# A change to a kernel

A Trainium2 kernel in raw Bass. Each change is traced through the code before it is run; then its result is given, and at the end why.

## The kernel

This version passes the check below. Parts that the changes do not touch are left out, as marked.

~~~python
from contextlib import ExitStack
import numpy as np
import concourse.bass as bass
from concourse import mybir
ALU = mybir.AluOpType
ACT = mybir.ActivationFunctionType
F32 = mybir.dt.float32
BF16 = mybir.dt.bfloat16
F16 = mybir.dt.float16
I32 = mybir.dt.int32
U32 = mybir.dt.uint32
B = 16
# ... lines 13 to 17 left out
L = PATCHES + TXT
T = B * L
H = 192
HC = H // 2
I, N, R, KC, NL = 384, 16, 48, 4, 16
IT = I // 128
# ... lines 24 to 26 left out
UNITS = B * NL
BANK = 512
YW = IT * L // 2
# ... lines 30 to 36 stand in the diff
CAP = -(-T // E_N * 2)
FE, FS = 768, 384
EF, SF = FE // 128, FS // 128
CH = 8
CW = T // CH
TS = 108
TPL = L // TS
TPC = CW // TS
SL = CAP // TS
# ... lines 46 to 56 left out
def reached(eng, s, count):
    if not isinstance(count, int) or count > 0:
        eng.wait_ge(s, count + BIAS)
def raise_counts(eng, *sems):
    for s in sems:
        eng.sem_inc(s, BIAS)
def embed(nc, cst, x_T, ins, raw_tables):
# ... lines 64 to 78 left out
    def place(half, r, c, image):
        seqs = x_T[:, half, :].rearrange("p (b t) -> p b t", b=B)
        row = {"top": 0, "bottom": G - 1}.get(r)
        col = {"left": 0, "right": G - 1}.get(c)
# ... lines 83 to 90 left out
    with ExitStack() as ctx:
        def sb(name, shape, dt=F32):
            return ctx.enter_context(nc.sbuf_tensor(name, shape, dt))
        def sem(name):
            return ctx.enter_context(nc.semaphore(name))
        w = sb("tok_w5", [HC, 5, 8, H])
        wv = sb("tok_wv", [HC, 8, 4, H])
        bias = sb("tok_bias", [HC, 2])
# ... lines 99 to 108 left out
        with nc.Block() as block:
            @block.sync
            def _(sp):
                sp.dma_start(w[:, :, :, :].rearrange("p k c d -> p (k c d)"), tok_w).then_inc(s_w, 16)
                sp.dma_start(bias[:, :], tok_b).then_inc(s_w, 16)
# ... lines 114 to 118 left out
                                 text[c]).then_inc(s_txt, 16)
                sp.wait_ge(s_txt, 32)
            @block.vector
# ... lines 122 to 127 stand in the diff
                for q in range(4):
                    hy, hx = q // 2, q % 2
                    oh, ow = (1 - hy), 2 * (1 - hx)
# ... lines 131 to 133 left out
                    for out, a, b in ((3, w[:, 0, 2 * q:2 * q + 2, :], k_of(keep_h, keep_w)),
# ... lines 135 to 139 left out
                        dve.tensor_tensor(v(out), a, b, ALU.add).then_inc(s_v, 1)
# ... lines 141 to 157 left out
            def _(act):
                act.dma_start(cst["ident"][:, :], ins["ident"]).then_inc(s_cst, 16)
                act.dma_start(cst["sel_c"][64:80, :, :].rearrange("p q m -> p (q m)"), sel_raw).then_inc(s_cst, 16)
                act.dma_start(cst["fold"][:, :], ins["fold"]).then_inc(s_cst, 16)
# ... lines 162 to 168 left out
                for i, (r, c, at, n, image) in enumerate(chunks):
                    for half in range(2):
# ... lines 171 to 175 left out
                        elif "b" in shape:
                            src = src.rearrange("p (b c) -> p b c", **shape)
                        act.activation(out, src, ACT.Identity, bias=bias[:, half:half + 1]).then_inc(s_ev, 1)
def first_norm(nc, cst, x_T, h_rows):
    with ExitStack() as ctx:
        sq = ctx.enter_context(nc.sbuf_tensor("ln_sq", [HC, 2, L], F32))
        rs = ctx.enter_context(nc.sbuf_tensor("ln_rs", [HC, L], F32))
        ps = ctx.enter_context(nc.psum_tensor("ln_ps", [HC, 2, BANK], F32))
# ... lines 184 to 186 left out
        s_sq = ctx.enter_context(nc.semaphore("s_ln_squares"))
# ... lines 188 to 190 left out
        ones96 = cst["ones96"]
        with nc.Block() as block:
# ... lines 193 to 198 left out
            def all_sequences(eng, step):
                step(-1, scale=False)
                with eng.Fori(0, B - 1) as b:
                    step(b)
                step(B - 1, centre=False)
            @block.tensor
            def _(pe):
                def step(b, centre=True, scale=True):
# ... lines 207 to 212 left out
                    if scale:
                        pe.wait_ge(s_sq, b + 1)
# ... lines 215 to 219 left out
                all_sequences(pe, step)
            @block.vector
            def _(dve):
                def step(b, centre=True, scale=True):
                    if centre:
                        dve.wait_ge(s_mean, b + 2)
                        for half in range(2):
                            dve.scalar_tensor_tensor(out=x_T[:, half, tokens(b + 1)], in0=ps[:, 0, 0:L], scalar=-1.0 / H,
                                                     in1=x_T[:, half, tokens(b + 1)], op0=ALU.mult, op1=ALU.add
                                                     ).then_inc(s_cen, 1)
                    if scale:
# ... lines 231 to 236 left out
                all_sequences(dve, step)
            @block.scalar
            def _(act):
                start_counts(act, s_rs)
                with act.Fori(0, B) as b:
# ... lines 242 to 244 left out
                    act.activation(sq[:, :, :], x_T[:, :, c], ACT.Square).then_inc(s_sq, 1)
                    after(act, s_var, b + 1)
                    after(act, s_out, 2 * b)
                    act.activation(rs[:, :], ps[:, 1, 0:L], ACT.Ln, bias=cst["eps"][0:HC, 0:1], scale=1.0 / H).then_inc(s_rs, 1)
                    after(act, s_rs, 2 * b + 1)
                    act.activation(rs[:, :], rs[:, :], ACT.Exp, scale=-0.5).then_inc(s_rs, 1)
# ... lines 251 to 253 left out
def run_layers(nc, cst, x_T, params, weights, b_rows, dt_rows, dtu_rows):
    ident, ones96, sel_c, fold = cst["ident"], cst["ones96"], cst["sel_c"], cst["fold"]
    with ExitStack() as ctx:
        def sb(name, shape, dt=F32):
            return ctx.enter_context(nc.sbuf_tensor(name, shape, dt))
        def sem(name):
            return ctx.enter_context(nc.semaphore(name))
# ... lines 261 to 266 left out
        w_o = sb("w_o", [128, IT, H])
        A_cur = sb("A_cur", [128, IT * N])
        cb_cur = sb("cb_cur", [128, IT])
# ... lines 270 to 275 stand in the diff
        u_pre = sb("u_pre", [128, IT * L])
        u_act = [sb(f"u_act{i}", [128, IT, L]) for i in range(2)]
        z_pre = sb("z_pre", [128, IT * L])
# ... lines 279 to 283 left out
        dtu = sb("dtu", [128, IT * L])
        dt_rep = sb("dt_rep", [128, NR, IT, L])
        dtu_rep = sb("dtu_rep", [128, NR, IT, L])
        y_gated = sb("y_gated", [128, IT, L])
        b_rep = sb("b_rep", [128, NQ, L])
        c_rep = sb("c_rep", [128, len(ON_POOL), L])
        dbu = [sb(f"dbu{i}", [128, IT, L]) for i in range(DRING)]
        h = [sb(f"h{i}", [128, IT, L]) for i in range(RING)]
        ps = ctx.enter_context(nc.psum_tensor("ps", [128, 8, BANK], F32))
# ... lines 293 to 296 left out
        pj = ps[:, 7, 0:YW]
# ... lines 298 to 300 left out
        s_scan = sem("s_scan")
        s_cbc = sem("s_cbc")
        s_prod = sem("s_prod")
        s_sum = sem("s_sum")
        s_pprod = sem("s_pprod")
        s_skip = sem("s_skip")
        s_gate = sem("s_gate")
        s_out = sem("s_out")
# ... lines 309 to 314 stand in the diff
        s_xn = sem("s_xn")
        s_u = sem("s_u")
        s_ur = sem("s_ur")
        s_cv = sem("s_cv")
        s_cvev = sem("s_cvev")
        s_ua = sem("s_ua")
        s_xp = sem("s_xp")
        s_xpev = sem("s_xpev")
# ... lines 323 to 329 stand in the diff
        s_zev = sem("s_zev")
        s_za = sem("s_za")
        s_pA = sem("s_pA")
# ... lines 333 to 336 left out
        s_cr = [sem(f"s_cr{q}") for q in range(len(ON_POOL))]
        s_dst = [sem("s_dst_dt"), sem("s_dst_dtu")]
        s_dtr = [sem(f"s_dtr{r}") for r in range(NR)]
        s_dur = [sem(f"s_dur{r}") for r in range(NR)]
# ... lines 341 to 353 left out
        def by_vector(u, s):
            if s < 0:
                return by_vector(u - 1, s + N)
            return (N - len(ON_POOL)) * u + sum(i not in ON_POOL for i in range(s + 1)) + 1
        def by_pool(u, s):
            if s < 0:
                return by_pool(u - 1, s + N)
            return len(ON_POOL) * u + sum(i in ON_POOL for i in range(s + 1)) + 1
        def te_bcast(pe, u, par, q):
            if q == 0:
                reached(pe, s_cq, u + 1)
            reached(pe, s_prod, by_vector(u, 4 * q - 1))
# ... lines 366 to 372 stand in the diff
            for half in range(2):
                for s in (2 * m, 2 * m + 1):
                    r = s % NR
                    src = h[s % RING][:, :, :].rearrange("p i t -> p (i t)")
                    mm = pe.matmul(y_ps[32 * r:32 * r + 32, half, :], fold[:, :], src[:, half * YW:(half + 1) * YW],
                                   start=(m in (0, 1)), stop=(m < 0))
            mm.then_inc(s_sum, 1)
# ... lines 380 to 388 left out
                               start=False, stop=False)
            if half == 1:
                mm.then_inc(s_skip, 1)
# ... lines 392 to 398 stand in the diff
                for c in range(2):
# ... lines 400 to 413 stand in the diff
            for it in range(IT):
# ... lines 415 to 430 stand in the diff
                for c in range(2):
# ... lines 432 to 439 stand in the diff
                reached(pe, s_cvev, 2 * k + 1)
            for it, lo, hi, t in pieces(half):
                for back in range(KC):
                    skip = max(0, back - t)
                    mm = pe.matmul(pj[:, lo + skip:hi], w_cv[:, it * KC + KC - 1 - back, :],
# ... lines 445 to 461 stand in the diff
                mm = pe.matmul(pj[0:XROWS, 0:L], w_x[:, it, :], u_act[par][:, it, :], start=(it == 0), stop=(it == IT - 1))
            mm.then_inc(s_xp, 1)
        def te_dt(pe, k, half):
            if half == 0:
                reached(pe, s_xpev, k + 1)
            else:
                reached(pe, s_dtev, 2 * k + 1)
            for it, lo, hi, t in pieces(half):
# ... lines 470 to 500 stand in the diff
            if s == 0:
                reached(act, s_pA, u + 1)
            if s < NR:
                wait(act, s_dtr[s], 16 * (u + 1))
            reached(act, s_scan, 16 * u + s - 1)
            for it in range(IT):
                ins = act.activation(decay[s % 2][:, it * L + 1:(it + 1) * L], dt_rep[:, s % NR, it, 1:L], ACT.Exp,
                                     scale=A_cur[:, it * N + s:it * N + s + 1])
            ins.then_inc(s_exp, 1)
        def se_copy_A(act, u):
            reached(act, s_exp, 16 * u)
            act.copy(A_cur[:, :], pick(A_all, IT * N, u)).then_inc(s_pA, 1)
        def se_copy_cb(act, k):
            reached(act, s_ua, k)
            act.copy(cb_cur[:, :], pick(cb_all, IT, k)).then_inc(s_pB, 1)
        def se_copy_nw(act, j):
            reached(act, s_xw, j)
            act.copy(nw_cur[:, :], pick(nw_all, 2, j)).then_inc(s_pN, 1)
        def half_of(tile, half):
            return tile[:, half * YW:(half + 1) * YW]
        def se_z(act, p, half):
            reached(act, s_z, 2 * p + half + 1)
            if half == 0:
                reached(act, s_za, p)
            act.copy(half_of(z_pre, half), pj).then_inc(s_zev, 1)
        def se_out(act, u, half):
            reached(act, s_out, 2 * u + half + 1)
            act.sem_inc(s_held, 1)
            act.copy(x_T[:, half, cols(u + B - 1)], pj[0:HC, 0:L]).then_inc(s_oev, 1)
        def se_ur(act, k, half):
            reached(act, s_u, 2 * k + half + 1)
            if half == 0:
                reached(act, s_cv, 2 * k)
            act.copy(half_of(u_raw, half), pj).then_inc(s_ur, 1)
        def se_conv(act, k, half):
# ... lines 536 to 542 stand in the diff
            reached(act, s_pB, k + 1)
            reached(act, s_skip, k - 1)
            for it in range(IT):
                ins = act.activation(u_act[par][:, it, :], u_pre[:, it * L:(it + 1) * L], ACT.Silu,
                                     bias=cb_cur[:, it:it + 1])
            ins.then_inc(s_ua, 1)
            if b1:
                reached(act, s_zev, 2 * k)
                reached(act, s_gate, k - 1)
                act.activation(z_act[1 - par][:, :, :].rearrange("p i t -> p (i t)"), z_pre[:, :],
                               ACT.Silu).then_inc(s_za, 1)
            act.preload_act_table_set(MAIN_SET)
        def se_sq(act, j):
# ... lines 556 to 565 stand in the diff
        def se_weighted_x(act, j, par):
            reached(act, s_pN, j + 1)
            reached(act, s_z, 2 * j - 2)
            act.sem_inc(s_held, 1)
            for c in range(2):
                ins = act.activation(x_norm[par][:, c, :], x_T[:, c, cols(j)], ACT.Copy, scale=nw_cur[:, c:c + 1])
            ins.then_inc(s_xw, 1)
        def se_xp(act, k):
            reached(act, s_xp, k + 1)
            wait(act, s_bst, 16 * k)
            act.activation(xp_rows[:, :], pj[0:XROWS, 0:L], ACT.Identity, bias=ident[0:XROWS, R:R + 1]).then_inc(s_xpev, 1)
# ... lines 577 to 583 stand in the diff
            act.activation(half_of(dt, half), pj, ACT.Relu).then_inc(s_dtev, 1)
        def se_softplus(act, p, step):
            if step == 0:
# ... lines 587 to 599 stand in the diff
            act.copy(c_rows[par][64:80, :], xp_rows[64:80, :]).then_inc(s_cq, 1)
        def scalar_step(act, u, par, scan=True, a1=True, b1=True):
            p, k, j = u + 1, u + 2, u + 3
            other = 1 - par
            if scan:
                se_copy_A(act, u)
            for n in range(N):
                if scan:
# ... lines 608 to 646 stand in the diff
            if s % 2 == 0:
                reached(dve, s_sum, 8 * u + s // 2 - 1)
            dve.tensor_tensor_scan(h[s % RING][:, :, :].rearrange("p i t -> p (i t)"), decay[s % 2],
                                   dbu[s % DRING][:, :, :].rearrange("p i t -> p (i t)"),
                                   0.0, ALU.mult, ALU.add).then_inc(s_scan, 1)
        def ve_product(dve, u, s):
            if s % 4 == 0:
                reached(dve, s_cbc, 4 * u + s // 4 + 1)
            reached(dve, s_scan, 16 * u + s + 1)
            dve.tensor_tensor(h[s % RING][:, :, :], h[s % RING][:, :, :],
                              c_ps.unsqueeze(1).broadcast_to([128, IT, L]), ALU.mult).then_inc(s_prod, 1)
        def ve_gate(dve, u, par):
            reached(dve, s_sum, 8 * u + 2)
            reached(dve, s_za, u)
            reached(dve, s_out, 2 * u)
# ... lines 662 to 671 stand in the diff
            for n in range(N):
                if scan:
                    ve_scan(dve, u, n)
                if n == 2 and scan:
                    ve_gate(dve, u, other)
# ... lines 677 to 684 stand in the diff
                wait(pool, s_dur[r], 16 * (u + 1))
            if r == 0:
                wait(pool, s_bq[q], 16 * (u + 1))
            reached(pool, s_scan, 16 * u + s + 1 - DRING)
            pool.tensor_tensor(dbu[s % DRING][:, :, :], dtu_rep[:, r, :, :],
                               b_rep[:, q, :].unsqueeze(1).broadcast_to([128, IT, L]), ALU.mult).then_inc(s_dbu, 1)
        def ge_product(pool, u, s):
            at = ON_POOL.index(s)
            reached(pool, s_cr[at], 16 * (u + 1))
            reached(pool, s_scan, 16 * u + s + 1)
            pool.tensor_tensor(h[s % RING][:, :, :], h[s % RING][:, :, :],
                               c_rep[:, at, :].unsqueeze(1).broadcast_to([128, IT, L]), ALU.mult).then_inc(s_pprod, 1)
        def ge_x_norm(pool, j, par):
            reached(pool, s_rstd, j + 1)
            reached(pool, s_xw, j + 1)
            pool.tensor_tensor(x_norm[par][:, :, :], x_norm[par][:, :, :],
# ... lines 701 to 714 stand in the diff
            p = u + 1
            for n in range(N):
                if scan:
# ... lines 718 to 729 stand in the diff
            for s in s_bq:
                wait(sp, s, 16 * (k - 1))
            for s in s_cr:
# ... lines 733 to 742 left out
        def sp_load_c(sp, u, par, at):
            s = ON_POOL[at]
            reached(sp, s_pprod, by_pool(u - 1, s))
            sp.sem_inc(s_go, 1)
            wait(sp, s_bst, 16 * (u + 1))
            n = N + s // NR * 4
# ... lines 749 to 755 stand in the diff
            src, rows = ((dt, dt_rows), (dtu, dtu_rows))[which]
            sp.dma_start(rows, src[:, :]).then_inc(s_dst[which], 16)
        def sp_load_dt(sp, u, r):
            reached(sp, s_exp, 16 * u + 12 + r + 1)
            sp.sem_inc(s_go, 1)
            wait(sp, s_dst[0], 16 * (u + 2))
            sp.dma_start(dt_rep[:, r, :, :].rearrange("p i t -> p (i t)"),
                         dt_rows[32 * r:32 * r + 32, :].unsqueeze(1).broadcast_to([32, 4, IT * L])).then_inc(s_dtr[r], 16)
        def sp_load_dtu(sp, u, r):
            reached(sp, s_dbu, 16 * u + 12 + r + 1)
            sp.sem_inc(s_go, 1)
            wait(sp, s_dst[1], 16 * (u + 2))
            sp.dma_start(dtu_rep[:, r, :, :].rearrange("p i t -> p (i t)"),
                         dtu_rows[32 * r:32 * r + 32, :].unsqueeze(1).broadcast_to([32, 4, IT * L])).then_inc(s_dur[r], 16)
        def sync_step(sp, u, par, scan=True, a1=True, b1=True, reload=None):
            p = u + 1
            if scan:
                sp_load_c(sp, u, par, len(ON_POOL) - 1)
            for q in range(NQ):
                if b1 and q < 3:
                    sp_load_b(sp, u, par, q)
                if b1 and q == 1:
                    sp_store_dt(sp, p, 0)
                    sp_store_dt(sp, p, 1)
# ... lines 780 to 790 stand in the diff
                sp_load_dt(sp, u, 2)
            if a1:
                sp_store_b(sp, u + 2, par)
            if b1:
                sp_load_dt(sp, u, 3)
                for at in range(len(ON_POOL) - 1):
# ... lines 797 to 814 left out
        def early(step, eng):
            step(eng, -3, 1, scan=False, a1=False, b1=False)
            step(eng, -2, 0, scan=False, b1=False)
            step(eng, -1, 1, scan=False)
        def all_units(step, eng):
            early(step, eng)
            with eng.Fori(0, UNITS // 2) as pair:
                for par in range(2):
                    step(eng, 2 * pair + par, par)
        with nc.Block() as block:
            @block.sync
            def _(sp):
# ... lines 827 to 872 left out
                sp.wait_ge(s_bst, 16 * (UNITS + 2))
                for s in s_bq + s_dtr + s_dur + s_dst:
                    sp.wait_ge(s, 16 * (UNITS + 1))
                for s in s_cr[:-1]:
                    reached(sp, s, 16 * (UNITS + 1))
                reached(sp, s_cr[-1], 16 * UNITS)
# ... lines 879 to 885 left out
            def _(pe):
                raise_counts(pe, s_skip, s_cbc, s_sum, s_u, s_cv, s_out, s_ss, s_xp, s_dtp, s_z)
                pe.wait_ge(s_free, FREED)
# ... lines 889 to 912 stand in the diff
                    dve.memset(h[i][:, :, :], 0.0).then_inc(s_free, 1)
                dve.memset(c_ps, 0.0).then_inc(s_free, 1)
                dve.memset(y_ps, 0.0).then_inc(s_free, 1)
                dve.wait_ge(s_free, FREED)
                all_units(vector_step, dve)
                ve_product(dve, UNITS, -1)
                ve_gate(dve, UNITS, (UNITS - 1) % 2)
            @block.gpsimd
            def _(pool):
                raise_counts(pool, s_dbu, s_dt, s_xn, s_pprod, *s_cr)
# ... lines 923 to 928 left out
                ge_product(pool, UNITS - 1, ON_POOL[-1])
def shared_expert(nc, cst, x_T, h_rows, ins, n_rows, score_rows, out):
    ident, ones96 = cst["ident"], cst["ones96"]
    with ExitStack() as ctx:
        def sb(name, shape, dt=F32):
            return ctx.enter_context(nc.sbuf_tensor(name, shape, dt))
        def sem(name):
            return ctx.enter_context(nc.semaphore(name))
# ... lines 937 to 940 left out
        w_d = sb("ws_d", [128, SF, H])
# ... lines 942 to 950 left out
        h_tok = sb("f_htok", [TS, H])
        n_tok = [sb(f"f_ntok{i}", [TS, TPL, H]) for i in range(2)]
        o_tok = [sb(f"f_otok{i}", [TS, TPL, H]) for i in range(2)]
        ps = ctx.enter_context(nc.psum_tensor("f_ps", [128, 8, BANK], F32))
        p_sum, p_gate = ps[0:HC, 0, 0:L], ps[0:E_N, 1, 0:L]
        p_g, p_u = [ps[:, 2 + i, 0:L] for i in range(2)], [ps[:, 4 + i, 0:L] for i in range(2)]
        p_down, p_n, p_h = ps[0:TS, 6, 0:H], ps[0:TS, 7, 0:H], ps[0:TS, 7, H:2 * H]
# ... lines 958 to 961 left out
        s_sq = sem("f_sqd")
# ... lines 963 to 976 left out
        def all_sequences(eng, step):
            step(-1, 1, back=False)
            with eng.Fori(0, B // 2 - 1) as pair:
                for i in range(2):
                    step(2 * pair + i, i)
            step(B - 2, 0)
            step(B - 1, 1, front=False)
        def tokens(b):
            return slice(b * L, b * L + L) if isinstance(b, int) else bass.ds(b * L, L)
        with nc.Block() as block:
            @block.sync
            def _(sp):
# ... lines 989 to 996 left out
                def step(b, i, front=True, back=True):
# ... lines 998 to 1019 left out
            def _(pe):
# ... lines 1021 to 1045 left out
                def step(b, i, front=True, back=True):
# ... lines 1047 to 1071 left out
            def _(act):
                def inverse_root(b, n):
                    after(act, s_sum, 3 * b + (1 if n == 0 else 3))
                    after(act, s_v, 8 * b + (0 if n == 0 else 6))
                    act.activation(rs[:, :], p_sum, ACT.Ln, bias=cst["eps"][0:HC, 0:1], scale=1.0 / H).then_inc(s_ln, 1)
                    after(act, s_ln, 4 * b + 2 * n + 1)
                    act.activation(rs[:, :], rs[:, :], ACT.Exp, scale=-0.5).then_inc(s_ln, 1)
                def tanh(b, i, it):
# ... lines 1080 to 1082 left out
                    act.activation(tg[j][:, :], p_g[j], ACT.Tanh, scale=0.5).then_inc(s_t, 1)
                def step(b, i, front=True, back=True):
                    f = b + 1
                    if front:
                        after(act, s_sum, 3 * f)
                        act.activation(sq[:, :, :], x_T[:, :, tokens(f)], ACT.Square).then_inc(s_sq, 1)
# ... lines 1089 to 1093 left out
                    if front:
                        after(act, s_v, 8 * f + 6)
                        act.activation(sq[:, :, :], nrm[1 - i][:, :, :], ACT.Square).then_inc(s_sq, 1)
                        inverse_root(f, 1)
                    if back:
                        for s in range(TPL):
# ... lines 1100 to 1103 left out
                            act.copy(n_tok[i][:, s, :], p_n).then_inc(s_cp, 1)
                            act.copy(h_tok[:, :], p_h).then_inc(s_cp, 1)
                    if front:
                        after(act, s_gp, f + 1)
                        after(act, s_scst, 16 * f)
                        act.activation(sc[:, :], p_gate, ACT.Exp, scale=-1.0).then_inc(s_e, 1)
# ... lines 1110 to 1112 left out
            def _(dve):
                def gated(b, i, it):
                    j = (i + it) % 2
                    after(dve, s_t, 3 * b + it + 1)
                    dve.scalar_tensor_tensor(out=gg[j][:, :], in0=tg[j][:, :], scalar=1.0, in1=p_g[j],
                                             op0=ALU.add, op1=ALU.mult).then_inc(s_act, 1)
                    after(dve, s_act, 6 * b + 2 * it + 3)
                    dve.tensor_tensor(av[:, it, :], gg[j][:, :], p_u[j], ALU.mult).then_inc(s_act, 1)
                def step(b, i, front=True, back=True):
                    f, j = b + 1, 1 - i
                    c = tokens(f)
                    if front:
# ... lines 1125 to 1131 left out
                        dve.tensor_tensor(nrm[j][:, :, :], x_T[:, :, c], res[j][:, :, :], ALU.add).then_inc(s_v, 1)
                        dve.tensor_tensor(stream[j][:, :, :], x_T[:, :, c], res[j][:, :, :], ALU.add).then_inc(s_v, 1)
                    if back:
                        gated(b, i, 0)
                    if front:
                        after(dve, s_sum, 3 * f + 2)
                        after(dve, s_v, 8 * f + 4)
                        for half in range(2):
                            dve.scalar_tensor_tensor(out=nrm[j][:, half, :], in0=p_sum, scalar=-1.0 / H, in1=nrm[j][:, half, :],
                                                     op0=ALU.mult, op1=ALU.add).then_inc(s_v, 1)
# ... lines 1142 to 1149 left out
                    if back:
                        for s in range(TPL):
# ... lines 1152 to 1154 left out
                            dve.scalar_tensor_tensor(out=o_tok[i][:, s, :], in0=p_down, scalar=0.5, in1=h_tok[:, :],
                                                     op0=ALU.mult, op1=ALU.add).then_inc(s_o, 1)
                    if front:
                        after(dve, s_e, f + 1)
                        dve.tensor_scalar(sc[:, :], sc[:, :], 1.0, None, ALU.add).then_inc(s_sc, 1)
# ... lines 1160 to 1165 left out
def choose_tokens(nc, cst, ins, score_rows, index, weight):
    ident = cst["ident"]
    with ExitStack() as ctx:
        def sb(name, shape, dt=F32):
            return ctx.enter_context(nc.sbuf_tensor(name, shape, dt))
        def sem(name):
            return ctx.enter_context(nc.semaphore(name))
        same = sb("c_same", [128, 128])
        before = sb("c_before", [128, 128])
# ... lines 1175 to 1181 left out
        step = sb("c_step", [128, 1], I32)
# ... lines 1183 to 1198 left out
        ps = ctx.enter_context(nc.psum_tensor("c_ps", [128, 8, BANK], F32))
# ... lines 1200 to 1206 left out
        s_sp = sem("c_split")
# ... lines 1208 to 1214 left out
        with nc.Block() as block:
# ... lines 1216 to 1223 left out
            def _(dve):
# ... lines 1225 to 1229 left out
                with dve.Fori(0, 30) as i:
# ... lines 1231 to 1240 left out
                    dve.tensor_tensor(t_bits[:, :], t_bits[:, :], step[:, :], ALU.bitwise_or).then_inc(s_bit, 1)
# ... lines 1242 to 1318 left out
            def _(act):
                start_counts(act, s_li, s_ix)
                for j in range(2 * TPC):
                    dst = (pos_T, s_T)[j // TPC]
                    act.wait_ge(s_tp, j + 1)
                    act.copy(dst[:, j % TPC * 128:(j % TPC + 1) * 128], ps[0:TS, 4 + j % 2, 0:128]).then_inc(s_tc, 1)
                act.wait_ge(s_v, 19)
                with act.Fori(0, E_N // 2) as pair:
                    for i in range(2):
# ... lines 1328 to 1332 left out
                        act.copy(lists[:, :].rearrange("p (a b) -> p a b", a=2), ps[0:5, 6:8, 0:L]).then_inc(s_li, 1)
                        after(act, s_cb, e + 1)
                        both = ps[0:TS, 5, 0:2 * SL].rearrange("p (t k) -> p t k", k=2)
                        act.copy(index[:, bass.ds(e * SL, SL)], both[:, :, 0]).then_inc(s_ix, 1)
                        act.copy(weight[:, bass.ds(e * SL, SL)], both[:, :, 1]).then_inc(s_ix, 1)
def experts(nc, cst, ins, n_rows, index, weight, out):
    ident = cst["ident"]
    with ExitStack() as ctx:
        def sb(name, shape, dt=F32):
            return ctx.enter_context(nc.sbuf_tensor(name, shape, dt))
        def sem(name):
            return ctx.enter_context(nc.semaphore(name))
# ... lines 1345 to 1355 left out
        ps = ctx.enter_context(nc.psum_tensor("e_ps", [128, 8, BANK], F32))
# ... lines 1357 to 1375 left out
        with nc.Block() as block:
# ... lines 1377 to 1423 left out
            def _(pe):
# ... lines 1425 to 1432 left out
                def body(e, i, pair):
# ... lines 1434 to 1445 left out
                    for t in range(SL):
                        after(pe, s_y, SL * e + t - 1 + SL)
                        for f in range(EF):
                            mm = pe.matmul(ps[0:TS, 6 + t % 2, 0:H], av[:, f, t * TS:(t + 1) * TS], w_d[i][:, f, :],
# ... lines 1450 to 1456 left out
            def _(act):
                def body(e, i, pair):
                    after(act, s_old, e)
                    after(act, s_y, SL * e)
                    act.copy(ix[i][:, :], index[:, bass.ds(e * SL, SL)]).then_inc(s_ix, 1)
                    act.copy(wt[i][:, :], weight[:, bass.ds(e * SL, SL)]).then_inc(s_ix, 1)
                    for t in range(SL):
# ... lines 1464 to 1466 left out
                        act.copy(x_e[:, :, t * TS:(t + 1) * TS],
                                 ps[0:HC, t % 2, 0:2 * TS].rearrange("p (c k) -> p c k", c=2)).then_inc(s_x, 1)
                    for r in range(GU):
                        after(act, s_gu, GU * e + r + 1)
                        after(act, s_gg, GU * e + r)
                        act.activation(tg[r % 2][:, :], ps[:, 2 + r % 2, 0:L], ACT.Tanh, scale=0.5).then_inc(s_t, 1)
# ... lines 1473 to 1476 left out
            def _(dve):
                def body(e, i, pair):
                    for r in range(GU):
# ... lines 1480 to 1482 left out
                        dve.scalar_tensor_tensor(out=gg[r % 2][:, :], in0=tg[r % 2][:, :], scalar=1.0, in1=ps[:, 2 + half, 0:L],
                                                 op0=ALU.add, op1=ALU.mult).then_inc(s_gg, 1)
# ... lines 1485 to 1491 left out
                    for t in range(SL):
                        after(dve, s_dn, SL * e + t + 1 + SL)
                        dve.tensor_scalar(y[i][:, t, :], ps[0:TS, 6 + t % 2, 0:H], wt[i][:, t:t + 1], 0.5,
# ... lines 1495 to 1500 left out
def program(nc, ins, out):
    h_rows = nc.dram_tensor("h_rows", (HC, 2 * T), F32, kind="Internal").ap()
    b_rows = nc.dram_tensor("b_rows", (2, 2 * N, L), F32, kind="Internal").ap()
    dt_rows = nc.dram_tensor("dt_rows", (128, IT * L), F32, kind="Internal").ap()
    dtu_rows = nc.dram_tensor("dtu_rows", (128, IT * L), F32, kind="Internal").ap()
    n_rows = nc.dram_tensor("n_rows", (T, H), F32, kind="Internal").ap()
    score_rows = nc.dram_tensor("score_rows", (E_N, T), F32, kind="Internal").ap()
    with ExitStack() as ctx:
        def sb(name, shape, dt=F32):
            return ctx.enter_context(nc.sbuf_tensor(name, shape, dt))
# ... lines 1511 to 1517 stand in the diff
            with ExitStack() as scoped:
                tables = {name: scoped.enter_context(nc.sbuf_tensor("tab" + name, [rows, NL * width], F32))
                          for name, rows, width in (("A", 128, IT * N), ("cb", 128, IT), ("nw", HC, 2))}
                embed(nc, cst, x_T, ins, tables)
                first_norm(nc, cst, x_T, h_rows)
                weights = {k: ins["w_" + k] for k in ("u", "z", "cv", "x", "dt", "d", "o")}
                run_layers(nc, cst, x_T, [tables[k] for k in ("A", "cb", "nw")], weights, b_rows, dt_rows,
                           dtu_rows)
            shared_expert(nc, cst, x_T, h_rows, ins, n_rows, score_rows, out)
        index = sb("index", [TS, E_N * SL], U32)
        weight = sb("weight", [TS, E_N * SL])
        choose_tokens(nc, cst, ins, score_rows, index, weight)
        experts(nc, cst, ins, n_rows, index, weight, out)
# ... lines 1531 to 1533 left out
def lay_out(a):
# ... lines 1535 to 1541 left out
    tok_w = a["L0_tok_W"].reshape(2, HP, 2, HP, 5, C_IN, H).transpose(4, 0, 2, 1, 3, 5, 6)
    tok_w = tok_w.reshape(5, 8, HC, H).transpose(2, 0, 1, 3).reshape(HC, 5 * 8 * H)
# ... lines 1544 to 1547 left out
    tab_A = a["L0_attn_A_log"].reshape(NL, IT, NR, 32, NQ, 4).transpose(3, 5, 0, 1, 4, 2).reshape(128, -1)
# ... lines 1549 to 1557 left out
    xp_pad[:, 0:R], xp_pad[:, 64:64 + N], xp_pad[:, 96:] = xp[:, 0:R], xp[:, R + N:], xp[:, R:]
# ... lines 1559 to 1562 left out
    sel = np.zeros((N, NQ, 32, 4), f32)
    for n in range(N):
# ... lines 1565 to 1570 left out
    return {
# ... lines 1572 to 1580 left out
        "w_o": k_tiles(a["L0_attn_out_proj_w"].transpose(0, 2, 1)).reshape(NL * 128, IT * H),
# ... lines 1582 to 1586 left out
        "we_d": k_tiles(a["L0_ffn_Wd"].transpose(0, 2, 1)).reshape(E_N * 128, EF * H),
        "ident": np.eye(128, dtype=f32), "sel_c": sel.reshape(N, NQ * 128), "fold": np.repeat(np.eye(32, dtype=f32), 4, axis=0),
# ... lines 1589 to 1603 left out
~~~

## The check

Each version is built for the chip and then run in the instruction-level simulator with its race detector on. The run must end, and the outputs must be finite and agree with the reference within bounds. A version can fail by a data race, a semaphore race, a deadlock, NaN or inf, wrong values, a read of memory that it has not written, or a refusal by the build. The simulator fills memory that was never written with NaN and refuses most reads of bytes that still belong to an earlier tile. The race detector takes semaphore waits and drains, with what follows from them, as order. Queue order serves between TensorE's matmuls and transposes, except in the row-tile case below; on another engine it does not order a compute instruction's write after an earlier compute instruction's read, whatever the distance. It also counts as data races, when nothing orders them, two engines on one PSUM bank and 32-partition quadrant, reads included; two matmuls from different row tiles of one tiling mode into one bank and quadrant; and two Pool instructions in which different Q7 cores both read or both write the same 16 partitions, the cores being counted from each operand's start partition. A wait on an engine's compute instruction covers its earlier compute instructions. Most reads of SBUF or PSUM bytes last written under another tensor's name are refused, padding included.

## Change 1, to the kernel above

~~~diff
--- before.py
+++ after.py
@@ -30,7 +30,7 @@
 NR = 4
 RING = 8
 DRING = 4
-ON_POOL = (3, 7, 13)
+ON_POOL = (5, 12)
 EPS = 1e-5
 HALF_ULP = 2.0 ** -24
 E_N = 16
@@ -122,6 +122,7 @@
             def _(dve):
                 dve.memset(cst["eps"][:, :], EPS)
                 dve.memset(cst["one"][:, :], 1.0)
+                dve.memset(cst["minus_one"][:, :], -1.0)
                 dve.memset(cst["ones96"][:, :], 1.0)
                 dve.wait_ge(s_w, 32)
                 done = 0
@@ -270,6 +271,7 @@
         nw_cur = sb("nw_cur", [HC, 2])
         A_all, cb_all, nw_all = params
         sq = sb("sq", [HC, 2, L])
+        ss = sb("ss", [HC, L])
         rstd = sb("rstd", [HC, L])
         x_norm = [sb(f"x_norm{i}", [HC, 2, L]) for i in range(2)]
         u_raw = sb("u_raw", [128, IT * L])
@@ -309,6 +311,7 @@
         s_oev = sem("s_oev")
         s_sq = sem("s_sq")
         s_ss = sem("s_ss")
+        s_ssev = sem("s_ssev")
         s_lnss = sem("s_lnss")
         s_rstd = sem("s_rstd")
         s_xw = sem("s_xw")
@@ -323,7 +326,6 @@
         s_dtp = sem("s_dtp")
         s_dtev = sem("s_dtev")
         s_sp = sem("s_sp")
-        s_d1 = sem("s_d1")
         s_dt = sem("s_dt")
         s_cq = sem("s_cq")
         s_z = sem("s_z")
@@ -366,7 +368,7 @@
             pe.matmul(c_ps, sel_c[64:80, q, :], c_rows[par][64:80, :], start=True, stop=True).then_inc(s_cbc, 1)
         def te_sum(pe, u, m):
             reached(pe, s_prod, by_vector(u, 2 * m + 1))
-            if (2 * m + 1) % N in ON_POOL:
+            if not {2 * m % N, (2 * m + 1) % N}.isdisjoint(ON_POOL):
                 reached(pe, s_pprod, by_pool(u, 2 * m + 1))
             if m == 0:
                 reached(pe, s_gate, u + 1)
@@ -392,7 +394,7 @@
         def te_z(pe, p, par, half):
             if half == 0:
                 wait(pe, s_wz, 16 * (layer(p) + 1))
-                reached(pe, s_lnss, p + 3)
+                reached(pe, s_dtev, 2 * p + 2)
             else:
                 reached(pe, s_zev, 2 * p + 1)
             for it, lo, hi, t in pieces(half):
@@ -400,14 +402,14 @@
                     mm = pe.matmul(pj[:, lo:hi], w_z[:, c, it * 128:it * 128 + 128], x_norm[par][:, c, t:t + hi - lo],
                                    start=(c == 0), stop=(c == 1))
             mm.then_inc(s_z, 1)
-        def te_out(pe, u, half, lone=False):
+        def te_out(pe, u, half, a1=True):
             if half == 0:
                 reached(pe, s_gate, u + 1)
                 wait(pe, s_wo, 16 * ((u + B - 1) // B + 1))
-                if lone:
+                if a1:
+                    reached(pe, s_ur, 2 * u + 6)
+                else:
                     reached(pe, s_dtev, 2 * u + 4)
-                else:
-                    reached(pe, s_zev, 2 * u + 4)
             else:
                 reached(pe, s_oev, 2 * u + 1)
             pe.matmul(pj[0:HC, 0:L], ident[0:HC, 0:HC], x_T[:, half, cols(u + B - 1)], start=True, stop=False)
@@ -415,16 +417,14 @@
                 mm = pe.matmul(pj[0:HC, 0:L], w_o[:, it, half * HC:(half + 1) * HC], y_gated[:, it, :],
                                start=False, stop=(it == IT - 1))
             mm.then_inc(s_out, 1)
-        def te_u(pe, k, par, half, scan, b1):
+        def te_u(pe, k, par, half, b1):
             if half == 0:
                 reached(pe, s_xn, k + 1)
                 wait(pe, s_wu, 16 * (layer(k) + 1))
-                if scan:
-                    reached(pe, s_oev, 2 * k - 2)
-                elif b1:
+                if b1:
                     reached(pe, s_zev, 2 * k)
                 else:
-                    reached(pe, s_lnss, k + 2)
+                    reached(pe, s_ssev, k + 2)
             else:
                 reached(pe, s_ur, 2 * k + 1)
             for it, lo, hi, t in pieces(half):
@@ -432,8 +432,10 @@
                     mm = pe.matmul(pj[:, lo:hi], w_u[:, c, it * 128:it * 128 + 128], x_norm[par][:, c, t:t + hi - lo],
                                    start=(c == 0), stop=(c == 1))
             mm.then_inc(s_u, 1)
-        def te_conv(pe, k, half):
+        def te_conv(pe, k, half, scan):
             if half == 0:
+                if scan:
+                    reached(pe, s_oev, 2 * k - 2)
                 wait(pe, s_wc, 16 * (layer(k) + 1))
                 reached(pe, s_ur, 2 * k + 2)
             else:
@@ -445,17 +447,17 @@
                                    u_raw[:, it * L + t + skip - back:it * L + t + hi - lo - back],
                                    start=(back == 0), stop=(back == KC - 1))
             mm.then_inc(s_cv, 1)
-        def te_ss(pe, j, b1):
-            reached(pe, s_sq, j + 1)
-            if b1:
-                reached(pe, s_dtev, 2 * j - 2)
+        def te_ss(pe, i, a1=True):
+            reached(pe, s_sq, i + 1)
+            if a1:
+                reached(pe, s_cvev, 2 * i - 2)
             else:
-                reached(pe, s_lnss, j)
+                reached(pe, s_ssev, i)
             for c in range(2):
                 mm = pe.matmul(pj[0:HC, 0:L], ones96[:, :], sq[:, c, :], start=(c == 0), stop=(c == 1))
             mm.then_inc(s_ss, 1)
         def te_xp(pe, k, par):
-            reached(pe, s_cvev, 2 * k + 2)
+            reached(pe, s_ssev, k + 3)
             reached(pe, s_ua, k + 1)
             wait(pe, s_wx, 32 * (layer(k) + 1))
             for it in range(IT):
@@ -470,31 +472,32 @@
                 mm = pe.matmul(pj[:, lo:hi], w_dt[:, it * 128:it * 128 + 128], xp_rows[0:RB, t:t + hi - lo],
                                start=True, stop=True)
             mm.then_inc(s_dtp, 1)
-        SUM_AT = {3: 0, 6: 1, 7: 2, 10: 3, 11: 4, 13: 5}
+        SUM_AT = {3: (0,), 5: (1,), 9: (2, 3), 11: (4,), 13: (5,)}
         def tensor_step(pe, u, par, scan=True, a1=True, b1=True):
             p, k, j = u + 1, u + 2, u + 3
             for n in range(N):
                 if scan and n % 4 == 1:
                     te_bcast(pe, u, par, n // 4)
-                if n == 0:
-                    te_ss(pe, j, b1)
-                if n in (0, 1) and scan:
-                    te_sum(pe, u, n - 2)
-                if n in (1, 2) and b1:
-                    te_z(pe, p, 1 - par, n - 1)
-                if n in (3, 4) and scan:
-                    te_out(pe, u, n - 3)
-                if n in (5, 6) and a1:
-                    te_u(pe, k, par, n - 5, scan, b1)
-                if n in (8, 9) and a1:
-                    te_conv(pe, k, n - 8)
-                if n == 12 and a1:
+                if n == 1 and scan:
+                    te_sum(pe, u, -2)
+                    te_sum(pe, u, -1)
+                if n in (0, 1) and b1:
+                    te_z(pe, p, 1 - par, n)
+                if n in (2, 3) and a1:
+                    te_u(pe, k, par, n - 2, b1)
+                if n in (4, 5) and scan:
+                    te_out(pe, u, n - 4)
+                if n in (6, 7) and a1:
+                    te_conv(pe, k, n - 6, scan)
+                if n == 10:
+                    te_ss(pe, j + 1, a1)
+                if n == 11 and a1:
                     te_xp(pe, k, par)
-                if n in (13, 14) and a1:
-                    te_dt(pe, k, n - 13)
-                if scan and n in SUM_AT:
-                    te_sum(pe, u, SUM_AT[n])
-                if n == 7 and scan:
+                if n in (12, 13) and a1:
+                    te_dt(pe, k, n - 12)
+                for m in SUM_AT.get(n, ()) if scan else ():
+                    te_sum(pe, u, m)
+                if n == 8 and scan:
                     te_skip(pe, u, par, 0)
                     te_skip(pe, u, par, 1)
         def se_decay(act, u, s):
@@ -536,7 +539,7 @@
             reached(act, s_cv, 2 * k + half + 1)
             if half == 0:
                 reached(act, s_ua, k)
-                reached(act, s_d1, k)
+                reached(act, s_dt, 4 * k - 2)
             act.copy(half_of(u_pre, half), pj).then_inc(s_cvev, 1)
         def se_silu(act, k, par, b1):
             reached(act, s_cvev, 2 * k + 2)
@@ -556,10 +559,14 @@
             reached(act, s_ss, j)
             act.sem_inc(s_held, 1)
             act.activation(sq[:, :, :], x_T[:, :, cols(j)], ACT.Square).then_inc(s_sq, 1)
+        def se_ss(act, i):
+            reached(act, s_ss, i + 1)
+            reached(act, s_lnss, i)
+            act.copy(ss[:, :], pj[0:HC, 0:L]).then_inc(s_ssev, 1)
         def se_log_ss(act, j):
-            reached(act, s_ss, j + 1)
+            reached(act, s_ssev, j + 1)
             reached(act, s_xn, j)
-            act.activation(rstd[:, :], pj[0:HC, 0:L], ACT.Ln, bias=cst["eps"][0:HC, 0:1], scale=1.0 / H).then_inc(s_lnss, 1)
+            act.activation(rstd[:, :], ss[:, :], ACT.Ln, bias=cst["eps"][0:HC, 0:1], scale=1.0 / H).then_inc(s_lnss, 1)
         def se_rstd(act, j):
             reached(act, s_lnss, j + 1)
             act.activation(rstd[:, :], rstd[:, :], ACT.Exp, scale=-0.5).then_inc(s_rstd, 1)
@@ -577,7 +584,7 @@
         def se_dt(act, k, half):
             reached(act, s_dtp, 2 * k + half + 1)
             if half == 0:
-                reached(act, s_sp, 3 * k)
+                reached(act, s_sp, 4 * k)
                 wait(act, s_dst[0], 16 * k)
                 wait(act, s_dst[1], 16 * k)
             act.activation(half_of(exp_x, half), pj, ACT.Abs)
@@ -587,13 +594,15 @@
                 reached(act, s_dtev, 2 * p + 2)
                 act.activation(exp_x[:, :], exp_x[:, :], ACT.Exp, scale=-1.0).then_inc(s_sp, 1)
             elif step == 1:
-                reached(act, s_sp, 3 * p + 1)
+                reached(act, s_sp, 4 * p + 1)
                 wait(act, s_dst[1], 16 * p)
                 act.activation(dtu[:, :], exp_x[:, :], ACT.Ln, bias=cst["one"][:, 0:1]).then_inc(s_sp, 1)
             else:
-                reached(act, s_d1, p)
+                reached(act, s_dt, 4 * p - 2)
                 reached(act, s_ua, p + 1)
                 act.activation(u_pre[:, :], exp_x[:, :], ACT.Identity, bias=cst["one"][:, 0:1]).then_inc(s_sp, 1)
+                reached(act, s_sp, 4 * p + 3)
+                act.activation(u_pre[:, :], u_pre[:, :], ACT.Identity, bias=cst["minus_one"][:, 0:1]).then_inc(s_sp, 1)
         def se_c_rows(act, p, par):
             reached(act, s_xpev, p + 1)
             reached(act, s_cbc, 4 * p - 4)
@@ -608,39 +617,42 @@
                     se_decay(act, u, n)
                 if n == 0 and b1:
                     se_softplus(act, p, 0)
+                    se_z(act, p, 0)
                 if n == 1:
                     act.preload_act_table_set(LOG_SET)
                     se_log_ss(act, j)
                     if b1:
                         se_softplus(act, p, 1)
                     act.preload_act_table_set(MAIN_SET)
-                if n in (2, 3) and b1:
-                    se_z(act, p, n - 2)
                 if n == 2:
+                    if b1:
+                        se_z(act, p, 1)
                     se_rstd(act, j)
                     se_copy_nw(act, j)
-                if n == 2 and b1:
-                    se_softplus(act, p, 2)
-                if n in (4, 5) and scan:
-                    se_out(act, u, n - 4)
+                    if b1:
+                        se_softplus(act, p, 2)
+                if n in (3, 4) and a1:
+                    se_ur(act, k, n - 3)
                 if n == 4 and b1:
                     se_c_rows(act, p, other)
+                if n in (5, 6) and scan:
+                    se_out(act, u, n - 5)
                 if n == 5 and a1:
                     se_copy_cb(act, k)
-                if n in (6, 7) and a1:
-                    se_ur(act, k, n - 6)
                 if n == 6:
                     se_weighted_x(act, j, other)
-                if n == 8:
+                if n == 7:
                     se_sq(act, j + 1)
-                if n in (10, 11) and a1:
-                    se_conv(act, k, n - 10)
+                if n in (8, 9) and a1:
+                    se_conv(act, k, n - 8)
+                if n == 10 and a1:
+                    se_silu(act, k, par, b1)
+                if n == 11:
+                    se_ss(act, j + 1)
                 if n == 12 and a1:
-                    se_silu(act, k, par, b1)
-                if n == 13 and a1:
                     se_xp(act, k)
-                if n in (14, 15) and a1:
-                    se_dt(act, k, n - 14)
+                if n in (13, 14) and a1:
+                    se_dt(act, k, n - 13)
         def ve_scan(dve, u, s):
             reached(dve, s_exp, 16 * u + s + 1)
             reached(dve, s_dbu, 16 * u + s + 1)
@@ -662,10 +674,6 @@
             dve.tensor_tensor(y_gated[:, :, :].rearrange("p i t -> p (i t)").rearrange("p (a b) -> p a b", a=2),
                               y_ps, z_act[par][:, :, :].rearrange("p i t -> p (i t)").rearrange("p (a b) -> p a b", a=2),
                               ALU.mult).then_inc(s_gate, 1)
-        def ve_log_error(dve, p):
-            reached(dve, s_sp, 3 * p + 3)
-            dve.scalar_tensor_tensor(out=dtu[:, :], in0=u_pre[:, :], scalar=-1.0, in1=dtu[:, :],
-                                     op0=ALU.add, op1=ALU.subtract).then_inc(s_d1, 1)
         def vector_step(dve, u, par, scan=True, a1=True, b1=True):
             p = u + 1
             other = 1 - par
@@ -677,8 +685,6 @@
                 if scan:
                     if n - 1 not in ON_POOL:
                         ve_product(dve, u, n - 1)
-                if n == 3 and b1:
-                    ve_log_error(dve, p)
         def ge_dbu(pool, u, s):
             q, r = s // NR, s % NR
             if s < NR:
@@ -701,14 +707,17 @@
                                rstd[:, :].unsqueeze(1).broadcast_to([HC, 2, L]), ALU.mult).then_inc(s_xn, 1)
         def ge_dt(pool, p, par, step):
             if step == 0:
-                reached(pool, s_sp, 3 * p + 1)
+                reached(pool, s_sp, 4 * p + 1)
                 pool.tensor_tensor(dt[:, :], dt[:, :], exp_x[:, :], ALU.add).then_inc(s_dt, 1)
             elif step == 1:
-                reached(pool, s_dt, 3 * p + 1)
-                reached(pool, s_d1, p + 1)
-                pool.tensor_tensor(dt[:, :], dt[:, :], dtu[:, :], ALU.subtract).then_inc(s_dt, 1)
+                reached(pool, s_dt, 4 * p + 1)
+                reached(pool, s_sp, 4 * p + 4)
+                pool.tensor_tensor(dt[:, :], dt[:, :], u_pre[:, :], ALU.subtract).then_inc(s_dt, 1)
+            elif step == 2:
+                reached(pool, s_dt, 4 * p + 2)
+                pool.tensor_tensor(dt[:, :], dt[:, :], dtu[:, :], ALU.add).then_inc(s_dt, 1)
             else:
-                reached(pool, s_dt, 3 * p + 2)
+                reached(pool, s_dt, 4 * p + 3)
                 reached(pool, s_ua, p + 1)
                 pool.tensor_tensor(dtu[:, :], dt[:, :], u_act[par][:, :, :].rearrange("p i t -> p (i t)"), ALU.mult).then_inc(s_dt, 1)
         def gpsimd_step(pool, u, par, scan=True, a1=True, b1=True):
@@ -718,12 +727,9 @@
                     ge_dbu(pool, u, n)
                     if (n - 4) % N in ON_POOL:
                         ge_product(pool, u if n >= 4 else u - 1, (n - 4) % N)
-                if n == 4 and b1:
-                    ge_dt(pool, p, 1 - par, 0)
-                if n == 8 and b1:
-                    ge_dt(pool, p, 1 - par, 1)
-                    ge_dt(pool, p, 1 - par, 2)
-                if n == 10:
+                if n in (3, 5, 6, 7) and b1:
+                    ge_dt(pool, p, 1 - par, (3, 5, 6, 7).index(n))
+                if n == 11:
                     ge_x_norm(pool, u + 3, 1 - par)
         def sp_store_b(sp, k, par):
             reached(sp, s_xpev, k + 1)
@@ -749,7 +755,7 @@
             sp.dma_start(c_rep[:, at, :], b_rows[par, n:n + 4, :].unsqueeze(0).broadcast_to([32, 4, L])
                          ).then_inc(s_cr[at], 16)
         def sp_store_dt(sp, p, which):
-            reached(sp, s_dt, 3 * p + 2 + which)
+            reached(sp, s_dt, 4 * p + 3 + which)
             sp.sem_inc(s_go, 1)
             for s in (s_dur if which else s_dtr):
                 wait(sp, s, 16 * p)
@@ -780,11 +786,13 @@
                 if reload and q < 2:
                     reload(q)
             if b1:
-                for r in range(NR):
-                    sp_load_dtu(sp, u, r)
+                sp_load_dtu(sp, u, 0)
+                sp_load_dt(sp, u, 0)
+                sp_load_dtu(sp, u, 1)
+                sp_load_dtu(sp, u, 2)
+                sp_load_dt(sp, u, 1)
+                sp_load_dtu(sp, u, 3)
                 sp_load_b(sp, u, par, 3)
-                for r in range(2):
-                    sp_load_dt(sp, u, r)
             if reload:
                 reload(2)
             if b1:
@@ -889,24 +897,26 @@
                 for half in range(2):
                     pe.matmul(y_ps[:, half, :], ident[:, :], h[0][:, :, :].rearrange("p i t -> p (i t)")[:, 0:YW],
                               start=True, stop=False)
+                te_ss(pe, 0, a1=False)
                 all_units(tensor_step, pe)
                 te_sum(pe, UNITS, -2)
                 te_sum(pe, UNITS, -1)
-                te_out(pe, UNITS, 0, lone=True)
-                te_out(pe, UNITS, 1, lone=True)
+                te_out(pe, UNITS, 0, a1=False)
+                te_out(pe, UNITS, 1, a1=False)
             @block.scalar
             def _(act):
                 raise_counts(act, s_xw, s_exp, s_pA, s_pB, s_pN, s_ur, s_cvev, s_ua, s_za, s_xpev, s_dtev, s_sp,
-                             s_cq, s_oev, s_sq, s_lnss, s_rstd, s_zev)
+                             s_cq, s_oev, s_sq, s_ssev, s_lnss, s_rstd, s_zev)
                 act.preload_act_table_set(MAIN_SET)
                 act.wait_ge(s_free, FREED)
                 se_sq(act, 0)
+                se_ss(act, 0)
                 all_units(scalar_step, act)
                 se_out(act, UNITS, 0)
                 se_out(act, UNITS, 1)
             @block.vector
             def _(dve):
-                raise_counts(dve, s_scan, s_prod, s_gate, s_d1)
+                raise_counts(dve, s_scan, s_prod, s_gate)
                 for d in decay:
                     dve.memset(d, 0.0).then_inc(s_free, 1)
                 for i in range(RING):
@@ -1511,7 +1521,7 @@
         cst = {
             "ident": sb("ident", [128, 128]), "ones96": sb("ones96", [HC, HC]),
             "sel_c": sb("sel_c", [80, NQ, 128]), "fold": sb("fold", [128, 32]), "eps": sb("eps", [128, 1]),
-            "one": sb("one", [128, 1]),
+            "one": sb("one", [128, 1]), "minus_one": sb("minus_one", [128, 1]),
         }
         with ExitStack() as stream:
             x_T = stream.enter_context(nc.sbuf_tensor("x_T", [HC, 2, T], F32))
~~~

### Trace

1. Hunks in order.
 - `ON_POOL` goes from `(3, 7, 13)` to `(5, 12)`: this alters the counts of `s_prod`, `s_pprod`, `s_cr` and the size of `c_rep`.
 - `minus_one` gets a memset and a tile; a tile `ss` [96, 216] and a semaphore `s_ssev` are added; `s_d1` is removed.
 - `te_sum`'s Pool wait; the predecessors of `te_z`, `te_out`, `te_u`, `te_conv`, `te_ss`, `te_xp` on bank 7 (`pj`); a new tensor order.
 - `se_ss` copies `pj` to `ss`; `se_log_ss` reads `ss`; `se_softplus` gains an increment (4 per unit); `ve_log_error` goes; `ge_dt` has four steps.
 - Sync load order, the prologue calls, `raise_counts`.

2. Who writes the new operands? `minus_one` is written by `dve.memset(cst["minus_one"][:, :], -1.0)` in embed's block, beside `one`; an earlier Block writes it under its own name. `ss` is written by `act.copy(ss[:, :], pj[0:HC, 0:L])` before `se_log_ss` waits `reached(act, s_ssev, j + 1)`. Both are closed. Growth is 864 + 4 bytes against one fewer `c_rep` slot (864), so no sum is needed.

3. The chain of `pj` in tensor order for a steady step u (p=u+1, k=u+2, j=u+3): z0 z1 (n=0,1), u0 u1 (2,3), out0 out1 (4,5), conv0 conv1 (6,7), ss(j+1) (10), xp (11), dt0 dt1 (12,13).
 - z0 waits `s_dtev` 2p+2: the previous step's k is p, so its evictions end at 2p+2. Good.
 - u0 waits `s_zev` 2k = 2p+2: good. out0 waits `s_ur` 2u+6 = 2k+2: good. conv0 waits `s_oev` 2k−2 = 2u+2: good; it also waits `s_ur` 2k+2.
 - ss with i=j+1=u+4 waits `s_cvev` 2i−2 = 2u+6 = 2k+2: good. xp waits `s_ssev` k+3 = u+5 = i+1: good. dt0 waits `s_xpev` k+1.
 All close in the steady state.

4. Early steps. The prologue runs ss(0), and `reached` with count 0 skips the wait. Step u=−3: j=0, only ss(1), with a1 False: waits `s_ssev` 1. Step −2 (a1, b1 False, k=0): u0 waits `s_ssev` k+2 = 2, that is ss(0), ss(1): good. conv without scan waits `s_ur` 2; ss(2) waits `s_cvev` 2; xp waits `s_ssev` 3; dt follows. Step −1: p=0, z waits `s_dtev` 2; u with k=1 waits `s_zev` 2; ss(3) waits `s_cvev` 4. Final out at UNITS waits `s_dtev` 2u+4: k of the last step is UNITS+1, giving 2(UNITS+2). Good. The chain closes.

5. Scalar order against tensor order, for a cycle. The activation stream holds z0 (n=0), z1 (n=2), ur0 ur1 (3,4), out (5,6), sq(j+1) at 7, conv (8,9), silu 10, ss 11, xp 12, dt (13,14). The order agrees with the tensor order. `se_sq` with j+1 waits `s_ss` j+1, so ss(j), done in the previous step. te_ss(j+1) waits `s_sq` j+2, issued at act n=7 and needed at tensor n=10. At u=−3 the act stream has log_ss(0), needing `s_ssev` 1 from the prologue; good. `se_ss(i)` waits `s_lnss` i, that is log of i−1 = j, issued at n=1 of the same step. Good.

6. `te_bcast`, at n=1,5,9,13, waits `s_prod` by_vector(u, 4q−1) before overwriting `c_ps`. by_vector(u,3) = 14u+4; 14u+7 at s=7; 14u+11 at s=11; s=−1 gives 14(u−1)+14 = 14u. The Vector product at s with s%4==0 waits `s_cbc`; s=0,4,8 are Vector slots, and s=12 is now on Pool. Which line then makes Vector wait for the fourth broadcast? `if s % 4 == 0: reached(dve, s_cbc, 4 * u + s // 4 + 1)` is the only printed `s_cbc` wait in `ve_product`. It runs under `if n - 1 not in ON_POOL`, so s=12 is skipped, and s=13, 14, 15 reach `c_ps` with only `reached(dve, s_scan, 16 * u + s + 1)`. Before, ON_POOL held 3, 7, 13, never a multiple of 4.

7. Could another wait of Vector cover cbc q=3? That matmul waits on `s_prod` for product 11 and, by queue, follows PE n=9..12 work. Vector's scan 13 waits `s_exp`, `s_dbu` and, at even s, `s_sum` 8u+s/2−1. Scan 14 waits `s_sum` 8u+6: te_sum is counted per m, two sums (−2, −1) plus m=0..5 per step, so 8u+6 is the sum with m=3, at PE n=9, ahead of the n=13 broadcast. Product 13 is issued after scan 14 (n=14 scans, then product n−1=13), so by `s_sum` it has seen only the sums up to n=9.

8. Other paths: scan 14 needs `s_exp` 14, issued by act at n=14, following act's dt0 at n=13, which waits `s_dtp` 2k+1. te_dt half 0 is issued on PE at n=12, and the n=13 broadcast follows it.
 - Decay s=14 is `se_decay(act, u, n)` at n=14, after dt0's eviction. This covers PE's matmuls up to te_dt half 0 only. PE at n=13 issues `te_bcast` first, then te_dt half 1, so `s_dtp` 2k+2 would cover cbc.
 - Act's dt1 eviction comes after decay 14 within n=14. So `s_exp` 14+1 proves dt0 complete, not the broadcast. Decay 15 follows dt1 and does cover it, but that serves scan 15 and product 14.

9. Is product 13 thus unordered against the broadcast? The broadcast q=3 writes `c_ps` once `s_prod` 14u+11 holds, whereas product 13 reads `c_ps` after scan 14. Neither `s_dbu` nor `s_sum` brings the broadcast: Pool's waits printed are on scans, `s_dur`, `s_bq`, `s_cr`. `ge_product(12)` uses `s_cr`, not `s_cbc`. The `s_dst`/`s_dtr` waits for s<NR concern other work. The remaining question is whether the first scanned units differ: at u=0 the same lines run. Product 13 has no vector-clock order after the q=3 matmul, so the pair is a data race, a PE write against a DVE read in one PSUM bank; if product 13 came early it would use the C rows of 8..11.

10. Remaining places, briefly. Sums: pairs (4,5) and (12,13) contain Pool products; the `isdisjoint` test covers s=12 as an even member. For m=2, by_pool(u,5) = 2u+1; m=6 is the next step's m=−2, where by_pool recurses to u−1, s=13: 2u. Good. `s_sp` counts: 1, 2, 3, 4 per unit match 4p+1, 4p+3, 4p+4. `s_dt` 4p−2 is step 1's increment for p−1, protecting `u_pre`. `se_conv` waits 4k−2 likewise. Pool step 2 waits only `s_dt`, yet step 1's wait on `s_sp` 4p+4 covers `dtu`'s Ln at 4p+2.

11. Forecast. The scalar and bank 7 chains close. The uncovered access is Vector's product 13 reading `c_ps` against the `te_bcast` q=3 write, since its only wait sat on product 12. The detector goes by waits, so timing that happens to be favourable does not help. A data race is the first failure expected.

Verdict before the run: it fails with a data race (chance of passing: 6 in 100).

### Result

The version failed with a data race.

~~~text
PsumBankConflict: PSUM bank conflict (core 0): DVE READ(ps) and the earlier PE WRITE(ps) both use PSUM bank 6, partitions 0-31, and nothing orders them: the earlier instruction is PE instruction #483 and engine DVE is only synchronized with PE instructions through #482.
Prior Instruction I-2170 :  PE Matmult wait:S[s_prod]>=R[PE_tmp_2167] out=[dt.float32@ps_set+3072:[[4096, 128], [1, 324]]] in=[dt.float32@c_rows0_set+20736:[[324, 16], [1, 324]], dt.float32@sel_c_set+33152:[[512, 16], [1, 128]]] start_tensor_calc=True stop_tensor_calc=True tile_size=(32, 128) tile_position=(64, 0)  update:S[s_cbc]++1
Current Instruction I-3329 : DVE TensorTensor wait:S[s_scan]>=R[DVE_tmp_3315] out=[dt.float32@h5_set:[[972, 128], [1, 972]]] in=[dt.float32@h5_set:[[972, 128], [1, 972]], dt.float32@ps_set+3072:[[4096, 128], [0, 3], [1, 324]]] op=AluOpType.mult  update:S[s_prod]++1
~~~

## Trying a fix

Step 6, closed by steps 7 to 9, found this. PE #483 is the `te_bcast` matmul for q=3 into `c_ps`; the DVE `TensorTensor` on `h5_set` is product 13. A repair must put an `s_cbc` wait on product 13, wherever the group's first product belongs to Pool.

~~~diff
--- before.py
+++ after.py
@@ -663,5 +663,5 @@
                                    0.0, ALU.mult, ALU.add).then_inc(s_scan, 1)
         def ve_product(dve, u, s):
-            if s % 4 == 0:
+            if s % 4 == 0 or s - 1 in ON_POOL:
                 reached(dve, s_cbc, 4 * u + s // 4 + 1)
             reached(dve, s_scan, 16 * u + s + 1)
~~~

Product 13 now waits for `s_cbc` 4u+4, the fourth broadcast. That matmul needs products only through 11 and PE work that precedes product 13, so no cycle arises. Product 6 gains a redundant wait for 4u+2, already met by product 4. Products 0, 4 and 8 keep theirs. The printed `pj`, `s_sum`, `s_sp` and `s_dt` counts agree. The remaining risk is a hidden fault in the reordered loads or left-out lines. Chance of passing: 85 in 100.

The patched version passed the check.

The pass confirms that the wait on product 13 closes the reported pair. It is a real cross-engine order, so the patch cures. The test looks back one step only, and that is enough here: the first Vector product of a group either has `s % 4 == 0` or comes right after a Pool step. The patched version was not run on a chip.

## Why change 1 failed

The deciding rule, from the check and the message, is that queue order on Vector does not order it after a TensorE write: a semaphore wait must, directly or through what it implies. In the kernel before change 1, step 12 was a Vector product, and its wait on `s_cbc` also covered 14 and 15. The Trainium skill's PSUM page says a TensorE write and a VectorE read on one bank and quadrant at once raise an error and spoil the read. On a chip the result could therefore be wrong when the timing is unlucky (not run).

The trace in hindsight. Steps 6 to 9 decided it; their finding holds.

False steps:
- Steps 1 and 2, "[96, 216]" and "864": the message shows 324 columns, so both `ss` and a `c_rep` slot take 1296 bytes.
- Step 6, "14u+4", "14u+7", "14u+11" and "14u": `by_vector` adds 1, giving 14u+5, 14u+8, 14u+12 and 14u+1.
- Step 9, "14u+11": 14u+12. Its list of Pool's printed waits omits those of `ge_dt` (`s_sp`, `s_dt`, `s_ua`) and of `ge_x_norm` (`s_rstd`, `s_xw`), and the printed `s_dst` waits are not tied to s<NR; none of these brings the broadcast.
- Step 10, "2u+1" and "2u": `by_pool` also adds 1, giving 2u+2 and 2u+1.

None changes the finding. The patched version keeps the bank 7 and softplus chains, so their closings stand under the check. No run showed a second fault. The 216 of steps 1 and 2 rested on left-out lines, since `PATCHES` and `TXT` are not printed; the message settles the width. Part of step 9 rested on them too, since the body of `sp_load_b` behind `s_bq` is left out; the message settles that no order came through it.

To carry over. When a change moves steps between engines, check every wait tied to a fixed step number: if that step leaves the engine, its later steps lose the order too, unless another wait brings it. Here product 14 still had it through decay 15 (step 8), and product 13 did not.
